# A change to a kernel

A Trainium2 kernel in raw Bass for eight cores. Each change is traced through the code before it is run; then its result is given, and at the end why.

## The inputs

From the reference program:

~~~python
kernel_name = 'mk_seq_postln_d2_jaxref_r8_5c4605'
~~~

The reference program's inputs, by name, type and shape, before any split over the cores:

~~~text
L0_attn_x: float32 [4, 1024, 128]
L0_attn_in_proj_w: float32 [4, 384, 128]
L0_attn_in_proj_b: float32 [4, 384]
L0_attn_out_proj_w: float32 [4, 128, 128]
L0_attn_out_proj_b: float32 [4, 128]
L0_attn_ffn1_w: float32 [4, 512, 128]
L0_attn_ffn1_b: float32 [4, 512]
L0_attn_ffn2_w: float32 [4, 128, 512]
L0_attn_ffn2_b: float32 [4, 128]
L0_attn_ln1_w: float32 [4, 128]
L0_attn_ln1_b: float32 [4, 128]
L0_attn_ln2_w: float32 [4, 128]
L0_attn_ln2_b: float32 [4, 128]
L0_attn_final_w: float32 [128]
L0_attn_final_b: float32 [128]
L0_ffn_w1_w: float32 [512, 128]
L0_ffn_w1_s: float32 [512]
L0_ffn_w2_w: float32 [512, 128]
L0_ffn_w2_s: float32 [512]
L0_ffn_h1_w: float32 [512, 512]
L0_ffn_h1_s: float32 [512]
L0_ffn_h2_w: float32 [512, 512]
L0_ffn_h2_s: float32 [512]
L0_ffn_w3_w: float32 [128, 512]
L0_ffn_w3_s: float32 [128]
L1_attn_Wq: float32 [128, 128]
L1_attn_bq: float32 [128]
L1_attn_Wk: float32 [128, 128]
L1_attn_bk: float32 [128]
L1_attn_Wv: float32 [128, 128]
L1_attn_bv: float32 [128]
L1_attn_Wp: float32 [128, 128]
L1_attn_bp: float32 [128]
L1_attn_lambda_q1: float32 [8, 1, 8]
L1_attn_lambda_k1: float32 [8, 1, 8]
L1_attn_lambda_q2: float32 [8, 1, 8]
L1_attn_lambda_k2: float32 [8, 1, 8]
L1_ffn_switch_w: float32 [128, 8]
L1_ffn_switch_b: float32 [8]
L1_ffn_w1: float32 [8, 128, 512]
L1_ffn_b1: float32 [8, 512]
L1_ffn_w2: float32 [8, 512, 128]
L1_ffn_b2: float32 [8, 128]
~~~

## The kernel

This version passes the check below. Parts that the changes do not touch are left out, as marked.

~~~python
import concourse.bass as bass
from concourse import mybir
from contextlib import ExitStack
import numpy as np
F32 = mybir.dt.float32
BF16 = mybir.dt.bfloat16
ALU = mybir.AluOpType
ACT = mybir.ActivationFunctionType
AX = mybir.AxisListType
CORES = 8
P = 128
B, T, D = 4, 1024, 128
LAYERS = 4
HEADS, HD = 16, 8
PAIRS = HEADS // 2
TEAM = 4
TEAMS = HEADS // TEAM
FF = 512
FT = FF // P
EXPERTS = 8
QT = T // P
HALF = T // 2
HT = HALF // P
EPS = 1e-5
SCALE = HD ** -0.5
LAMBDA_INIT = 0.8
BLOCK_TILES = ((0, 4), (4, 2), (6, 2))
NBLK = len(BLOCK_TILES)
HROWS = 64
Q_PARTS = (0, 0, 0, 1, 2, 1)
K_PARTS = (1, 2, 0, 0, 0, 1)
PART_BLOCKS = len(Q_PARTS)
PART_ROWS = PART_BLOCKS * HD
MAX_ROW = PART_ROWS + 6
EXTRA_ROWS = HROWS - PART_ROWS
ROW_BLOCKS = HROWS // HD
MASKED = -1e30
LOWEST = -3e38
LN1_W, LN1_B, LN2_W, LN2_B, BQ, BK, B1 = 0, 1, 2, 3, 4, 5, 6
N_COLS = B1 + FT
BV, BO, B2 = 0, 1, 2
# ... lines 42 to 58 stand in the diff
HIDDEN_STEPS = 1
GELU_STEPS = 2
FFN2_STEPS = 2
FFN2_ADD = 1.5
PROJ_ADD = 0.75
SPLIT_STEPS = 3.5
WRITE_STEPS = 4
NORM2 = 5
NORM4 = 6
NORM_STEP = 0.33
EARLY_FROM = 1
EARLY = 3
def token_cols(t):
    return slice((t % 4) * P, (t % 4 + 1) * P)
def tokens(b_):
    return b_.rearrange("p (t d) -> p t d", d=P)
# ... lines 75 to 81 stand in the diff
        self.first_diag = tile0 if causal else QT
        self.t0, self.st0, self.pv0 = t0, st0, pv0
# ... lines 84 to 93 stand in the diff
        self.ticks = len(self.st) // 2
        self.end = t0 + self.ticks - 1
        order = [j for j, _, _ in self.groups]
        self.last_group = [max(order.index(j) for _, _, j, _, _ in b) for b in self.st]
        self.at = {(h, j): (i, col) for i, b in enumerate(self.st) for col, h, j, _, _ in b}
        self.banks = []
        by_half = []
        for half in range(2):
            banks = []
            scores = [(r, h, kb, min(HALF, n - kb * HALF), causal and n - kb * HALF <= HALF)
                      for r in range(nt) for h in range(half, TEAM, 2)
                      for n in [(tile0 + r + 1) * P if causal else T] for kb in range((n + HALF - 1) // HALF)]
            for score in sorted(scores, key=lambda a: -a[3]):
                for b in banks:
                    col = b[-1][0] + b[-1][1][3]
                    if col + score[3] <= HALF:
                        b.append((col, score))
                        break
                else:
# ... lines 113 to 121 stand in the diff
        return slice(HROWS * (h % 2), HROWS * (h % 2 + 1))
    def first_col(self, j):
        return max(0, (j - self.first_diag) * P) if self.causal else 0
    def group_tick(self, i):
        _, after, more = self.groups[i]
        return self.t0 + (after + 1) // 2 - 1 + more
# ... lines 128 to 135 stand in the diff
class Plan:
    def __init__(self, units, pauses=()):
        self.units, self.total = units, units[-1].end + 1
        self.first, self.last = units[0].bank_ticks[0], units[-1].end + OUT_LAG + 1
        self.unit_at = {u.t0 + c: (u, c) for u in units for c in range(u.ticks)}
        ring = {g: [] for g in range(self.first, self.last + 1)}
        self.split_at, self.groups_at = {}, {}
        for u in units:
            for i in range(len(u.banks)):
                ring[u.bank_ticks[i]].append(("score", u, i))
        for u in units:
            ring[u.found + MAX_DELAY].append(("max", u, 0))
            ring[u.end + OUT_LAG].append(("out", u, 0))
            self.split_at.setdefault(u.found + 1, []).append(u)
            for i in range(len(u.groups)):
                self.groups_at.setdefault(u.group_tick(i) + PV_LAG, []).append((u, i))
        for g in pauses:
            to = g + EARLY_FROM
            for later in range(to + 1, min(to + EARLY, self.last) + 1):
                ring[to] += [a for a in ring.get(later, ()) if a[0] == "score"]
                if later in ring:
                    ring[later] = [a for a in ring[later] if a[0] != "score"]
        self.ring, self.place = {}, {}
        n = 0
        for g in range(self.first, self.last + 1):
            self.ring[g] = []
            for what, u, i in sorted(ring[g], key=lambda a: ("score", "max", "out").index(a[0])):
                self.ring[g].append((what, u, i, n))
                self.place[what, u.index, i] = n
                n += 1
class Side:
    def __init__(self, before, blk, ffn, project, final, start, pace=1.0):
        self.blk, (self.tile0, self.nt) = blk, BLOCK_TILES[blk]
        self.W = self.nt * P
        self.ffn, self.project, self.final = ffn, project, final
        self.first = project == 0 and blk == 0
        self.tiles = slice(self.tile0, self.tile0 + self.nt)
        self.cols = slice(self.tile0 * P, (self.tile0 + self.nt) * P)
        self.base = dict(before)
        norm = NORM2 if self.nt == 2 else NORM4
        self.moments_tick = NORM_STEP * self.nt
        steps = []
        if ffn is not None:
            steps += [("turn", 1, 1), ("proj", 1, PROJ_STEPS), ("norm", 0, norm), ("turn_norm", 1, TURN_STEPS)]
            steps += [(("hidden", f), 1, HIDDEN_STEPS) for f in range(FT)] + [("gelu", 0, GELU_STEPS), ("ffn2", 1, FFN2_STEPS)]
        if final:
            steps += [("norm2", 0, norm), ("sum", 0, 3), ("norm3", 0, norm)]
        if project is not None:
            steps += [("norm2", 0, norm), ("turn2", 1, TURN_STEPS), ("q", 1, 1), ("k", 1, 1), ("v", 1, 1),
                      ("split", 0, SPLIT_STEPS), ("write", 0, WRITE_STEPS)]
        self.step, item, tick = {}, before["items"], start
        for name, items, ticks in steps:
            self.step[name] = (int(np.ceil(tick)), item)
            item += items
            tick += ticks * pace
        self.norm_ticks, self.end = norm, tick
        norms = (ffn is not None) + (project is not None) + 2 * bool(final)
        made = {"items": item - before["items"], "norms": norms, "tiles": norms * self.nt, "ffn": int(ffn is not None),
                "projects": int(project is not None), "finals": int(final)}
        self.after = {k: before[k] + made[k] for k in before}
    NOTHING = {"items": 0, "norms": 0, "tiles": 0, "ffn": 0, "projects": 0, "finals": 0}
def build(nc, x_in, own_in, layer_wi, layer_wo, layer_f1, layer_f2, layer_cols, layer_rows,
# ... lines 198 to 201 left out
    with ctx:
# ... lines 203 to 210 left out
        minus_one = sb("minus_one", [P, 4, TEAM])
# ... lines 212 to 253 left out
        q_bufs = [sb(f"q_buf{i}", [P, PAIRS, nt * P], BF16) for i, (_, nt) in enumerate(BLOCK_TILES)]
# ... lines 255 to 265 left out
        all_parts = [sb(f"parts{i}", [P, 2, nt, TEAM, t0 + nt]) for i, (t0, nt) in enumerate(BLOCK_TILES)]
        neg_max = sb("neg_max", [P, 2, 4, TEAM])
        max_bf = sb("max_bf", [P, 2, 8 * TEAM], BF16)
        maxT = sb("maxT", [8 * TEAM, 2, P], BF16)
        o_sum = sb("o_sum", [P, 2, 4, TEAM, HD + 1])
        o_rec = sb("o_rec", [P, 2, 4, TEAM])
# ... lines 272 to 277 left out
        psum = ctx.enter_context(nc.psum_tensor("psum", [P, 8 * 512], F32))
# ... lines 279 to 282 left out
        def signals(stage, names):
            return {n: ctx.enter_context(nc.semaphore(f"{stage}_{n}")) for n in names.split()}
# ... lines 285 to 290 left out
        SC, SD = signals("causal", ATT + LOADED), signals("differential", ATT)
# ... lines 292 to 295 left out
        ST = signals("tern", "turned xnT gate up silu hidden h1 g1 h2 g2 w3 scaled sum" + LN)
        SM = signals("moe", "turned xnT bias_loaded loaded0 loaded1 loaded2 logits step gate hidden gelu y tmp acc stored lexp" + LN)
        def norm_begin(v, s, src, tiles, norms=0, at=0):
            for t in range(tiles):
                nc.vector.bn_stats(stats[:, at + t, :], src[:, t, :]).then_inc(s["stats"], 1)
            norm_moments(v, s, tiles, norms, at)
        def norm_moments(v, s, tiles, norms, at):
            v.wait_ge(s["stats"], tiles * (norms + 1))
            for t in range(tiles):
                nc.vector.bn_aggr(mv[:, at + t, :], stats[:, at + t, :]).then_inc(s["moments"], 1)
            v.wait_ge(s["moments"], tiles * (norms + 1))
            nc.vector.tensor_scalar(var_eps[:, at:at + tiles], mv[:, at:at + tiles, 1], EPS, None, ALU.add)\
                .then_inc(s["var"], 1)
        def norm_end(v, s, src, dst, tiles, norms=0, at=0):
            v.wait_ge(s["rstd"], norms + 1)
            for t in range(tiles):
                nc.vector.tensor_scalar(dst[:, t, :], src[:, t, :], mv[:, at + t, 0:1], rstd[:, at + t:at + t + 1],
# ... lines 313 to 316 left out
        def layer_norm_pool(g, s, tiles, norms=0, at=0):
            g.wait_ge(s["var"], norms + 1)
            nc.gpsimd.tensor_tensor(rstd[:, at:at + tiles], var_eps[:, at:at + tiles], neg_half[:, at:at + tiles], ALU.pow)\
# ... lines 320 to 323 left out
        def write_part(e, kind, part, src, cols, dst, order, signal):
            n = cols.stop - cols.start
            blocks = [i for i in range(len(order)) if order[i] == part]
            step = blocks[1] - blocks[0] if len(blocks) > 1 else 1
            e.dma_start(dst[kind, blocks[0]:blocks[-1] + 1:step, :, :, :, cols].rearrange("b d a h t -> (d a h) b t"),
                        src[:, part, 0:n].unsqueeze(1).broadcast_to([P, len(blocks), n])).then_inc(signal, 16)
# ... lines 330 to 370 left out
        def side_sync(a, sp):
# ... lines 372 to 376 left out
            if a.project is not None:
                l = a.project
                if l > 0:
                    yield a.step["v"][0]
                    for half in range(2):
                        sp.wait_ge(SC[f"q_loaded{a.blk}{half}"], 32 * l)
                        sp.wait_ge(SC[f"k_loaded{a.blk}{half}"], 32 * l)
                for part in range(3):
                    yield (a.step["v"][0] + 1, a.step["split"][0] + 2, a.step["write"][0])[part]
                    sp.wait_ge(s[("part1", "part2", "part3")[part]], 2 * b["projects"] + 2)
                    write_part(sp, 0, part, q_part, a.cols, q_rows, Q_PARTS, s["written"])
                    write_part(sp, 0, part, k_part, a.cols, k_rows, K_PARTS, s["written"])
# ... lines 389 to 393 left out
                if l > 0:
                    sp.wait_ge(SC["exp_done"], st_after[l - 1, a.blk])
                for half in range(2):
                    load_queries(sp, 0, q_bufs[a.blk], a.cols, half, SC[f"q_loaded{a.blk}{half}"])
                    load_keys(sp, 0, l % 2, a.cols, half, SC[f"k_loaded{a.blk}{half}"])
        def side_tensor(a, pe):
# ... lines 400 to 408 left out
            if a.ffn is not None:
# ... lines 410 to 412 left out
                pe.wait_ge(SC["normed"], units_after[l, a.blk])
# ... lines 414 to 439 left out
            if a.project is not None:
# ... lines 441 to 450 left out
                for o, name in enumerate("qk"):
# ... lines 452 to 461 left out
        def side_scalar(a, e):
# ... lines 463 to 480 left out
            if a.project is not None:
# ... lines 482 to 494 left out
                for full, part in ((q32, q_part), (k32, k_part)):
                    nc.scalar.activation(part[:, 0, 0:a.W], full[:, 0:a.W], ACT.Identity).then_inc(s["part1"], 1)
                for i, (full, part) in enumerate(((q32, q_part), (k32, k_part))):
                    yield a.step["split"][0] + 1 + i
                    e.wait_ge(s["rest"], 2 * b["projects"] + i + 1)
                    nc.scalar.activation(part[:, 1, 0:a.W], full[:, 0:a.W], ACT.Identity).then_inc(s["part2"], 1)
# ... lines 501 to 506 left out
        def side_gpsimd(a, g):
# ... lines 508 to 528 left out
            if a.project is not None:
                yield from side_norm_pool(a, g, which, "norm2")
                if not a.first:
                    yield from side_split(a, g, nc.gpsimd)
        def side_split(a, e, engine):
            s, b = SS, a.base
            for i, (full, part) in enumerate(((q32, q_part), (k32, k_part))):
                yield a.step["split"][0] + 0.5 * i
                e.wait_ge(s["part1"], 2 * b["projects"] + i + 1)
                engine.tensor_tensor(full[:, 0:a.W], full[:, 0:a.W], part[:, 0, 0:a.W],
                                     ALU.subtract).then_inc(s["rest"], 1)
            for i, (full, part) in enumerate(((q32, q_part), (k32, k_part))):
                yield a.step["split"][0] + 2 + 0.5 * i
                e.wait_ge(s["part2"], 2 * b["projects"] + i + 1)
                engine.tensor_tensor(part[:, 2, 0:a.W], full[:, 0:a.W], part[:, 1, 0:a.W],
# ... lines 544 to 561 left out
        def side_vector(a, v):
# ... lines 563 to 590 left out
            if a.project is not None:
                l = a.project
                if l == 0:
                    yield a.step["norm2"][0]
                    v.wait_ge(S0["x0" if a.blk == 0 else "x1"], 16)
# ... lines 596 to 614 left out
                if a.first:
                    yield from side_split(a, v, nc.vector)
        def beside(sides, part, engine):
            def all_parts():
                for a in sides:
                    yield from part(a, engine)
# ... lines 621 to 630 left out
        def attention(s, units, sides, kind):
            pauses = [a.step["gelu"][0] for a in sides if a.ffn is not None]
            plan = Plan(units, pauses)
            causal_kind = kind == 0
            queries_of = q_bufs if causal_kind else diff_bufs
            group_of = [u.pv0 + i for u in units for i in u.last_group]
            parts_of = all_parts if causal_kind else [all_parts[-1]] * 2
            ticks = range(plan.first, plan.last + 1)
# ... lines 639 to 642 left out
            def seen(b_, u, i):
                return b_[:, 0:u.st[i][-1][0] + u.st[i][-1][4]]
            with nc.Block() as block:
                @block.sync
                def _(sp):
# ... lines 648 to 652 left out
                    for g in ticks:
# ... lines 654 to 657 left out
                        for what, u, i, n in plan.ring[g]:
                            if what == "max":
                                sp.wait_ge(s["ring_free"], n + 1)
                                for h in range(2):
                                    r = HROWS * h + MAX_ROW
                                    sp.dma_start(queries_of[u.blk][r:r + 2, 2 * u.team:2 * u.team + 2, :],
                                                 maxT[4 * u.nt * h:4 * u.nt * (h + 1), u.index % 2, :])\
                                        .then_inc(s[f"max_rows{u.index % 2}"], 16)
                    run_side(float("inf"))
                    for par in range(2):
                        sp.wait_ge(s[f"max_rows{par}"], 32 * (len(units) // 2))
                @block.gpsimd
                def _(g):
                    run_side = beside(sides, side_gpsimd, g)
                    def split_max(u):
                        g.wait_ge(s["max_found"], u.index + 1)
                        if u.index >= 2:
                            g.wait_ge(s["ring_full"], plan.place["max", u.index - 2, 0] + 1)
                        nm = neg_max[:, u.index % 2, 0:u.nt].rearrange("p t (a h) -> p h a t", h=2)
                        halves = max_bf[:, u.index % 2, 0:8 * u.nt].rearrange("p (h l a t) -> p h l a t", h=2, l=2, a=2)
                        nc.gpsimd.tensor_copy(halves[:, :, 0], nm).then_inc(s["max_step"], 1)
                        g.wait_ge(s["max_step"], u.index + 1)
                        nc.gpsimd.tensor_tensor(halves[:, :, 1], nm, halves[:, :, 0],
                                                ALU.subtract).then_inc(s["max_ready"], 1)
                    def normalise(u, n):
                        p, nt, tile0 = u.index % 2, u.nt, u.tile0
                        g.wait_ge(s["ring_free"], n + 1)
                        if u is not units[-1]:
                            nc.gpsimd.tensor_tensor(o_rec[:, p, 0:nt], o_sum[:, p, 0:nt, :, HD], minus_one[:, 0:nt, :],
                                                    ALU.pow).then_inc(s["o_step"], 1)
                            g.wait_ge(s["o_step"], u.index + 1)
                        else:
                            g.wait_ge(s["o_last"], 1)
                        nc.gpsimd.tensor_tensor(
                            attn[:, tile0:tile0 + nt, TEAM * HD * u.team:TEAM * HD * (u.team + 1)]
                            .rearrange("p t (h d) -> p t h d", h=TEAM),
                            o_sum[:, p, 0:nt, :, 0:HD],
                            o_rec[:, p, 0:nt].unsqueeze(3).broadcast_to([P, nt, TEAM, HD]), ALU.mult)\
                            .then_inc(s["normed"], 1)
                    if causal_kind:
                        nc.gpsimd.memset(neg_half[:], -0.5).then_inc(S0["memset"], 1)
                        g.wait_ge(S0["memset"], 1)
                        run_side(plan.first - 1)
                        set_up_pool(g)
                        g.wait_ge(S0["memset"], MEMSETS)
                    for tick in ticks:
                        run_side(tick)
                        for u in plan.split_at.get(tick, ()):
                            split_max(u)
                        for what, u, i, n in plan.ring.get(tick - 1, ()):
                            if what == "out":
                                normalise(u, n)
                    for what, u, i, n in plan.ring[plan.last]:
                        if what == "out":
                            normalise(u, n)
                    run_side(float("inf"))
                @block.tensor
                def _(pe):
                    run_side = beside(sides, side_tensor, pe)
                    def ring(n):
                        if n >= RING:
                            pe.wait_ge(s["ring_free"], n - RING + 1)
                        return ring_bank(n)
                    def open_scores(u, i, n):
                        if i == 0 and u.team % (TEAMS // 2) == 0:
                            half = u.team // (TEAMS // 2)
                            if causal_kind:
                                pe.wait_ge(s[f"q_loaded{u.blk}{half}"], 32 * (u.layer + 1))
                                for b in range(u.blk + 1):
                                    pe.wait_ge(s[f"k_loaded{b}{half}"], 32 * (u.layer + 1))
                            else:
# ... lines 729 to 766 stand in the diff
                            if what == "score":
# ... lines 768 to 779 stand in the diff
                        if g == 0:
                            if u.index > 0:
                                pe.wait_ge(s["o_evac"], u.index)
                            if causal_kind and u.team == 0:
                                pe.wait_ge(SS["free"], values_ready[u.layer, u.blk])
                        c0 = u.first_col(j)
                        for h in range(TEAM):
                            i, col = u.at[h, j]
                            mm = nc.tensor.matmul(bank(PV_BANK)[32 * h:32 * h + HD + 1, c0:u.W],
                                                  v_augs[u.layer % 2][:, j, TEAM * u.team + h, :],
                                                  probs[:, (u.st0 + i) % PROBS, col:col + u.W - c0],
                                                  start=g == 0, stop=g == len(u.groups) - 1, skip_group_check=True)
                        mm.then_inc(s["pv_done"], 1)
                    def turn_max(u, n):
                        dst = ring(n)
                        pe.wait_ge(s["max_ready"], u.index + 1)
                        nc.tensor.transpose(dst[0:8 * u.nt, 0:P // 2].bitcast(BF16), max_bf[:, u.index % 2, 0:8 * u.nt],
                                            identb[:, :]).then_inc(s["ring_full"], 1)
                    def turn_out(u, n):
                        dst = ring(n)
                        pe.wait_ge(s["o_evac"], u.index + 1)
                        for t in range(u.nt):
                            mm = nc.tensor.transpose(dst[:, token_cols(t)], o_sb[:, u.index % 2, token_cols(t)], ident[:, :])
                        mm.then_inc(s["ring_full"], 1)
                    if causal_kind:
                        run_side(plan.first - 1)
                        pe.wait_ge(S0["memset"], MEMSETS)
                        for t in range(4):
                            nc.tensor.matmul(bank(PV_BANK)[:, token_cols(t)], zeros[:, :], zeros[:, :],
                                             start=True, stop=True)
                    for g in ticks:
                        items = plan.ring[g]
                        banks = [a for a in items if a[0] == "score"]
                        u_, c = plan.unit_at.get(g, (None, 0))
                        if u_:
                            banks += [("turned", u_, i, u_.st0 + i) for i in (2 * c, 2 * c + 1)]
                        for at in range(0, len(banks), 2):
                            fill(banks[at:at + 2])
                        for what, u, i, n in items:
                            if what == "max":
                                turn_max(u, n)
                        for u, i in plan.groups_at.get(g, ()):
                            values(u, i)
                        for what, u, i, n in items:
                            if what == "out":
                                turn_out(u, n)
                        run_side(g)
                    run_side(float("inf"))
                @block.scalar
                def _(a):
                    run_side = beside(sides, side_scalar, a)
                    def evacuate(u):
                        a.wait_ge(s["pv_done"], u.pv0 + len(u.groups))
                        if u.index >= 2:
                            a.wait_ge(s["ring_full"], plan.place["out", u.index - 2, 0] + 1)
                        nc.scalar.activation(o_sb[:, u.index % 2, 0:u.W], bank(PV_BANK)[:, 0:u.W], ACT.Identity)\
                            .then_inc(s["o_evac"], 1)
                    ended = {u.end + EVAC_LAG: u for u in units}
                    if causal_kind:
                        a.wait_ge(S0["memset"], 1)
                        nc.scalar.activation(lam_exp[:, 0, :], neg_half[:, 0:HEADS // 2], ACT.Exp)
                        run_side(plan.first - 1)
                    for g in ticks:
# ... lines 843 to 846 left out
                        for i in (2 * c, 2 * c + 1) if u else ():
                            n = u.st0 + i
# ... lines 849 to 855 left out
                def _(v):
                    run_side = beside(sides, side_vector, v)
                    def row_max(u, i, n):
                        v.wait_ge(s["ring_full"], n + 1)
                        parts = parts_of[u.blk][:, u.index % 2]
                        scores = u.banks[i]
                        col, (r, h, kb, m, _) = scores[0]
# ... lines 863 to 867 left out
                        else:
                            for col, (r, h, kb, m, _) in scores:
# ... lines 870 to 874 left out
                        if i == len(u.banks) - 1:
                            v.wait_ge(s["ring_free"], n + 1)
                            if u.index >= 2:
                                v.wait_ge(s["max_ready"], u.index - 1)
                            nc.vector.tensor_reduce(neg_max[:, u.index % 2, 0:u.nt, :],
                                                    parts, op=ALU.max,
                                                    axis=AX.X, negate=True).then_inc(s["max_found"], 1)
                    def copy_max(u, n):
                        v.wait_ge(s["ring_full"], n + 1)
                        if u.index >= 2:
                            v.wait_ge(s[f"max_rows{u.index % 2}"], 32 * (u.index // 2))
                        nc.vector.tensor_copy(maxT[0:8 * u.nt, u.index % 2, :],
                                              ring_bank(n)[0:8 * u.nt, 0:P // 2].bitcast(BF16)).then_inc(s["ring_free"], 1)
                    def copy_out(u, n):
                        v.wait_ge(s["ring_full"], n + 1)
                        if u.index >= 2:
                            v.wait_ge(s["normed"], u.index - 1)
                        src = ring_bank(n)[:, 0:u.W].rearrange("p (t h c) -> p t h c", t=u.nt, h=TEAM)
                        nc.vector.tensor_copy(o_sum[:, u.index % 2, 0:u.nt], src[:, :, :, 0:HD + 1])\
                            .then_inc(s["ring_free"], 1)
                        if u is units[-1]:
                            v.wait_ge(s["ring_free"], n + 1)
                            nc.vector.reciprocal(o_rec[:, u.index % 2, 0:u.nt], o_sum[:, u.index % 2, 0:u.nt, :, HD])\
                                .then_inc(s["o_last"], 1)
                    if causal_kind:
# ... lines 900 to 902 left out
                        run_side(plan.first - 1)
                        v.wait_ge(S0["low"], NBLK)
                    for g in ticks:
                        run_side(g)
                        for at, (what, u, i, n) in enumerate(plan.ring[g]):
                            run_side(g + at / len(plan.ring[g]))
                            if what == "score":
                                row_max(u, i, n)
                            elif what == "max":
# ... lines 912 to 915 left out
        def turned_half(a, turned, signal, dst, b0, h):
            a.wait_ge(turned, 4 * (h + 1))
            nc.scalar.activation(dst[:, h * HALF:(h + 1) * HALF], bank(b0 + h), ACT.Identity).then_inc(signal, 1)
        def tail_stage():
# ... lines 920 to 922 left out
            turned = xnT[:, HALF:T]
# ... lines 924 to 927 left out
            with nc.Block() as block:
                @block.sync
                def _(sp):
# ... lines 931 to 936 left out
                    for h in range(2):
                        for part in range(3):
                            sp.wait_ge(p[("k_part1", "k_part2", "k_part3")[part]], h + 1)
                            write_part(sp, 1, part, k_part, halves[h], k_rows, K_PARTS, p["k_written"])
                            if h == 1:
                                sp.wait_ge(p[("q_part1", "q_part2", "q_part3")[part]], 1)
                                write_part(sp, 1, part, q_part, halves[0], q_rows, Q_PARTS, p["q_written"])
# ... lines 944 to 950 left out
                def _(g):
# ... lines 952 to 956 left out
                def _(pe):
                    run_side = beside(last_sides, side_tensor, pe)
                    def turn(h):
                        for t in range(HT):
                            mm = nc.tensor.transpose(bank(TURN)[:, token_cols(t)], x[:, tiles[h].start + t, :], ident[:, :])
                        mm.then_inc(s["turned"], 1)
                    def gates(h, run):
                        pe.wait_ge(s["xnT"], (1, 2)[h])
                        for f in range(FT):
# ... lines 966 to 968 left out
                            elif h:
                                pe.wait_ge(s["g2"], FT * h)
                            for i, (w, signal) in enumerate(((tw1, s["gate"]), (tw2, s["up"]))):
                                nc.tensor.matmul(bank(2 * i + f % 2), w[:, f * P:(f + 1) * P], turned, start=True, stop=True)\
                                    .then_inc(signal, 1)
                                run(1 + 2 * f + i)
                    def layer(h, which, f, run):
# ... lines 976 to 987 left out
                    def last_layer(h, run):
# ... lines 989 to 991 left out
                        for t in range(HT):
                            to, = (b for b, (first, last) in SUMS[h] if first <= t < last)
# ... lines 994 to 1020 left out
                    for which in range(2):
                        for f in range(FT):
                            layer(0, which, f, run_side)
# ... lines 1024 to 1029 left out
                    layer(1, 0, 0, nothing)
                    layer(1, 0, 1, nothing)
                    pe.wait_ge(s["scaled"], 1)
                    project(0)
                    for which, f in [(0, f) for f in range(2, FT)] + [(1, f) for f in range(FT)]:
                        layer(1, which, f, nothing)
# ... lines 1036 to 1040 left out
                def _(a):
                    run_side = beside(last_sides, side_scalar, a)
                    count = [0]
                    def copy_turned(dst):
                        count[0] += 1
                        a.wait_ge(s["turned"], count[0])
# ... lines 1047 to 1063 left out
                    def second_part(full, part, rest, n, signal):
                        a.wait_ge(rest, n)
                        nc.scalar.activation(part[:, 1, :], full[:, :], ACT.Identity).then_inc(signal, 1)
                    copy_turned(turned)
# ... lines 1068 to 1077 left out
                    copy_turned(turned)
# ... lines 1079 to 1098 left out
                def _(v):
# ... lines 1100 to 1107 left out
                    def add_up(h):
                        for n, (b, (first, last)) in enumerate(SUMS[h]):
                            where = slice(spare[h].start + first, spare[h].start + last)
                            mine = x[:, tiles[h].start + first:tiles[h].start + last, :]
                            v.wait_ge(s["w3"], HT * h + last)
                            nc.vector.tensor_tensor(xb[:, where, :], tokens(bank(b))[:, first:last],
                                                    over_tiles(trows[:, S_W3, :], last - first), ALU.mult)\
# ... lines 1115 to 1118 left out
                            for t in range(first, last):
# ... lines 1120 to 1129 left out
                    def third_part(full, part, ready, n, signal):
                        v.wait_ge(ready, n)
                        nc.vector.tensor_tensor(part[:, 2, :], full[:, :], part[:, 1, :], ALU.subtract).then_inc(signal, 1)
# ... lines 1133 to 1177 left out
        def differential_stage():
            s = SF
            with nc.Block() as block:
                @block.gpsimd
                def _(g):
# ... lines 1183 to 1186 left out
                def _(v):
# ... lines 1188 to 1197 left out
                def _(a):
                    turned_half(a, s["attn_turned"], s["attnT"], xnT, 0, 0)
                @block.tensor
                def _(pe):
# ... lines 1202 to 1207 left out
        def experts_stage():
            s, loaded = SM, experts_loaded
            with nc.Block() as block:
                @block.sync
                def _(sp):
# ... lines 1213 to 1219 left out
                def _(g):
                    layer_norm_pool(g, s, HT)
                @block.tensor
                def _(pe):
                    turn_tensor(pe, s["turned"], x_own, HT, 0)
# ... lines 1225 to 1240 left out
                def _(a):
                    turned_half(a, s["turned"], s["xnT"], xnT, 0, 0)
# ... lines 1243 to 1252 left out
                def _(v):
# ... lines 1254 to 1325 left out
        units = make_units([(l, i, t0, nt, True) for l in range(LAYERS) for i, (t0, nt) in enumerate(BLOCK_TILES)])
        last_unit = {(u.layer, u.blk): u for u in units}
        st_after = {k: u.st0 + len(u.st) for k, u in last_unit.items()}
        pv_after = {k: u.pv0 + len(u.groups) for k, u in last_unit.items()}
        units_after = {k: u.index + 1 for k, u in last_unit.items()}
# ... lines 1331 to 1336 left out
        for l in range(LAYERS):
            for i in range(NBLK):
                start = max(sides[-1].end - 3 * (sides[-1].project is not None), last_unit[l, i].end + SIDE_LAG)
                sides.append(Side(sides[-1].after, i, l, l + 1 if l + 1 < LAYERS else None, l + 1 == LAYERS, start,
                                  SIDE_PACE))
        last_sides = [Side(sides[-2].after, NBLK - 1, LAYERS - 1, None, True, 0, LAST_PACE)]
        values_ready = {(a.project, a.blk): a.step["v"][1] + 1 for a in sides if a.project is not None}
        attention(SC, units, sides[:-1], 0)
# ... lines 1345 to 1348 left out
def kernel(**inputs):
# ... lines 1350 to 1352 left out
    bf16 = np.dtype(ml_dtypes.bfloat16)
    g = {k: np.asarray(v) for k, v in inputs.items()}
# ... lines 1355 to 1358 left out
    def spread(v):
        return np.broadcast_to(v[None], (P,) + v.shape)
    def tiles(w):
        return w.reshape(-1, P, w.shape[-1]).transpose(1, 0, 2)
    order = np.arange(D).reshape(PAIRS, 2, HD).transpose(2, 0, 1).reshape(D)
    def qkv(w_t):
        return np.concatenate([w_t[:, order], w_t[:, D + order], w_t[:, 2 * D:]], 1)
    layer_cols = np.stack([np.concatenate([
# ... lines 1367 to 1369 left out
    layer_rows = np.stack([spread(np.stack([a("in_proj_b")[i, 2 * D:], a("out_proj_b")[i], a("ffn2_b")[i]]))
                           for i in range(LAYERS)])
    tail_cols = np.concatenate([columns(g["L0_ffn_" + n]) for n in ("w1_s", "w2_s", "h1_s", "h2_s")]
                               + [columns(g["L1_attn_bq"][order]), columns(g["L1_attn_bk"][order])], 1)
    tail_rows = spread(np.stack([a("final_w"), a("final_b"), g["L0_ffn_w3_s"], g["L1_attn_bv"], g["L1_attn_bp"]]))
    lambdas = spread(np.stack([g["L1_attn_lambda_" + n][:, 0, :] for n in ("q1", "k1", "q2", "k2")]))
    pos = np.arange(T)
    ident = np.eye(P, dtype=np.float32)
    at = np.arange(P)
    eye = np.eye(HROWS, dtype=np.float32)[at % HROWS].astype(bf16)
    masked = np.where(at[:, None] > at[None, :], MASKED, 0.0)
    later = np.stack([masked.reshape(2, HROWS, P), masked.T.reshape(2, HROWS, P)])
    later = np.concatenate([later.transpose(2, 0, 1, 3)] * 2).astype(bf16)
    slopes = ((2.0 ** -(2.0 ** -(np.log2(HEADS) - 3))) ** np.arange(1, HEADS + 1)).astype(np.float32)
    q_heads = np.zeros((2, HEADS, EXTRA_ROWS, T), bf16)
    rest = slopes.copy()
    for i in range(3):
        part = rest.astype(bf16)
        q_heads[0, :, 2 * i:2 * i + 2, :] = part[:, None, None]
        rest = rest - part.astype(np.float32)
    q_extra = q_heads.reshape(2, PAIRS, 2, EXTRA_ROWS // HD, HD, T).transpose(0, 3, 4, 1, 2, 5)
    k_extra = np.zeros((EXTRA_ROWS, T), bf16)
# ... lines 1392 to 1396 left out
    halves = np.eye(2, dtype=np.float32)
    arrays = {
        "x": x_tiles[0], "own": spread(halves[0]),
        "layer_wi": np.stack([qkv(w.T) for w in a("in_proj_w")]),
        "layer_wo": a("out_proj_w").transpose(0, 2, 1),
        "layer_f1": a("ffn1_w").transpose(0, 2, 1),
        "layer_f2": np.stack([tiles(a("ffn2_w")[i].T) for i in range(LAYERS)]),
# ... lines 1404 to 1408 left out
        "diff_w": qkv(np.concatenate([g["L1_attn_Wq"].T, g["L1_attn_Wk"].T, g["L1_attn_Wv"].T], 1)),
# ... lines 1410 to 1412 left out
        "moe_w2": np.stack([tiles(g["L1_ffn_w2"][e]) for e in range(EXPERTS)]),
# ... lines 1414 to 1419 left out
    for name in arrays:
        arrays[name] = np.ascontiguousarray(arrays[name])
# ... lines 1422 to 1426 left out
    per_core = [dict(shared, in_x=np.ascontiguousarray(x_tiles[c // 2]),
                     in_own=np.ascontiguousarray(spread(halves[c % 2]))) for c in range(CORES)]
    result = run_bass_kernel_spmd(nc, per_core, core_ids=list(range(CORES)))
    o = np.stack([result.results[c]["out"] for c in range(CORES)])
    return o.transpose(0, 2, 1, 3).reshape(B, T, D)
~~~

## The check

Each version is built for the chip and then run in the instruction-level simulator with its race detector on. The run must end, and the outputs must be finite and agree with the reference within bounds. A version can fail by a data race, a semaphore race, a deadlock, NaN or inf, wrong values, a read of memory that it has not written, or a refusal by the build. The simulator fills memory that was never written with NaN and refuses most reads of bytes that still belong to an earlier tile.

## Change 1, to the kernel above

~~~diff
--- before.py
+++ after.py
@@ -42,17 +42,23 @@
 S_W1, S_W2, S_H1, S_H2, T_BQ, T_BK = 0, 4, 8, 12, 16, 17
 N_TCOLS = 18
 FIN_W, FIN_B, S_W3, T_BV, T_BP = range(5)
-LEAD = 14
+A_LEAD = 14
+A_LENGTH = 6.67
+B_LEAD = 20
+B_LENGTH = 7.3
+C_LEAD = 14
+C_LENGTH = 8
+PASS_ONE = ((A_LEAD, A_LENGTH), (B_LEAD, B_LENGTH), (C_LEAD, C_LENGTH))
 MAX_DELAY = 2
 PV_LAG = 2
 EVAC_LAG = 3
 OUT_LAG = 4
-SIDE_LAG = 6
+SIDE_LAG = 7
 RING = 3
 ST_RING = 3
 ST_BANK0, PV_BANK, SIDE_BANK = RING, RING + ST_RING, RING + ST_RING + 1
 PROBS = 12
-SIDE_PACE = 0.8
+SIDE_PACE = 0.9
 LAST_PACE = 1.1
 TURN_STEPS = 1.5
 PROJ_STEPS = 1
@@ -75,7 +81,7 @@
 def over_tiles(row, n):
     return row.unsqueeze(1).broadcast_to([P, n, row.shape[-1]])
 class Unit:
-    def __init__(self, index, layer, blk, tile0, nt, team, causal, t0, st0, pv0):
+    def __init__(self, index, layer, blk, tile0, nt, team, causal, t0, st0, pv0, first, length):
         self.index, self.layer, self.blk, self.team, self.causal = index, layer, blk, team, causal
         self.tile0, self.nt, self.W = tile0, nt, nt * P
         self.keys = tile0 + nt if causal else QT
@@ -84,10 +90,8 @@
         def piece(col, h, j):
             return col, h, j, self.first_col(j), self.W - self.first_col(j)
         if nt == 4:
-            self.st = [[piece(0, h, 0)] for h in range(TEAM)]
-            self.st += [[piece(0, h, 1), piece(3 * P, h, 3)] for h in range(TEAM)]
-            self.st += [[piece(0, h, 2), piece(2 * P, h + 2, 2)] for h in range(2)]
-            self.groups = [(0, 4, 0), (1, 8, 0), (3, 8, 1), (2, 10, 0)]
+            self.st = [[piece(0, h, j)] for j in range(self.keys) for h in range(TEAM)]
+            self.groups = [(j, TEAM * (j + 1), 0) for j in range(self.keys)]
         else:
             self.st = [[piece(0, h, j), piece(self.W, h, j + 1)] for j in range(0, self.keys, 2) for h in range(TEAM)]
             self.groups = [(j, TEAM * (j // 2 + 1), int(j % 2 and j + 1 < self.keys)) for j in range(self.keys)]
@@ -113,9 +117,14 @@
                     banks.append([(0, score)])
             by_half.append(banks)
         self.banks = [b for both in zip(*by_half) for b in both]
-        first = t0 - LEAD
-        self.bank_ticks = [first + i * self.ticks // len(self.banks) for i in range(len(self.banks))]
-        self.found = first + self.ticks - 1
+        self.bank_ticks = [int(np.floor(first + i * length / len(self.banks))) for i in range(len(self.banks))]
+        self.found = int(np.ceil(first + length)) - 1
+    def steps(self, what, i):
+        if what == "score":
+            diagonal = [ends for _, (_, _, _, _, ends) in self.banks[i]]
+        else:
+            diagonal = [j >= self.first_diag for _, _, j, _, _ in self.st[i]]
+        return [(at, part) for at, masked in enumerate(diagonal) for part in range(3 if masked else 1)]
     def place(self, h):
         return h % 2, 2 * self.team + h // 2
     def rows(self, h):
@@ -128,8 +137,11 @@
 def make_units(blocks):
     units, t0, st0, pv0 = [], 0, 0, 0
     for layer, blk, tile0, nt, causal in blocks:
+        lead, length = PASS_ONE[blk if causal else -1]
+        block_start = t0
         for team in range(TEAMS):
-            u = Unit(len(units), layer, blk, tile0, nt, team, causal, t0, st0, pv0)
+            u = Unit(len(units), layer, blk, tile0, nt, team, causal, t0, st0, pv0,
+                     block_start - lead + team * length, length)
             units.append(u)
             t0, st0, pv0 = t0 + u.ticks, st0 + len(u.st), pv0 + len(u.groups)
     return units
@@ -729,38 +741,36 @@
                                 pe.wait_ge(SPROJ[f"q_loaded{u.blk}{half}"], 32)
                                 pe.wait_ge(SPROJ[f"k_loaded{half}"], 64)
                         ring(n)
-                    def score(u, i, n, step):
-                        at, part = divmod(step, 3)
+                    def score(u, i, n, at, part, last):
                         col, (r, head, kb, m, diagonal) = u.banks[i][at]
                         half, pair, rows = *u.place(head), u.rows(head)
                         if part == 0:
                             mm = nc.tensor.matmul(ring_bank(n)[:, col:col + m], queries_of[u.blk][rows, pair, r * P:(r + 1) * P],
                                                   k_buf[rows, u.layer % 2, pair, kb * HALF:kb * HALF + m],
                                                   start=True, stop=not diagonal)
-                        elif diagonal:
+                        else:
                             first = col + m - P + (part - 1) * HROWS
                             mm = nc.tensor.matmul(ring_bank(n)[:, first:first + HROWS], later[rows, 0, part - 1, :],
                                                   eye[rows, :], start=False, stop=part == 2)
-                        if step == 3 * len(u.banks[i]) - 1 - 2 * (not diagonal):
+                        if last:
                             mm.then_inc(s["ring_full"], 1)
                     def open_turned(u, i, n):
                         if i == 0:
                             pe.wait_ge(s[f"max_rows{u.index % 2}"], 32 * (u.index // 2 + 1))
                         if n >= ST_RING:
                             pe.wait_ge(s["exp_done"], n - ST_RING + 1)
-                    def turned_scores(u, i, n, step):
-                        at, part = divmod(step, 3)
+                    def turned_scores(u, i, n, at, part, last):
                         col, head, j, c0, w = u.st[i][at]
                         half, pair, rows = *u.place(head), u.rows(head)
                         diagonal = j >= u.first_diag
                         if part == 0:
                             mm = nc.tensor.matmul(st_bank(n)[:, col:col + w], k_buf[rows, u.layer % 2, pair, j * P:(j + 1) * P],
                                                   queries_of[u.blk][rows, pair, c0:u.W], start=True, stop=not diagonal)
-                        elif diagonal:
+                        else:
                             first = col + (part - 1) * HROWS
                             mm = nc.tensor.matmul(st_bank(n)[:, first:first + HROWS], later[rows, 1, part - 1, :],
                                                   eye[rows, :], start=False, stop=part == 2)
-                        if step == 3 * len(u.st[i]) - 1 - 2 * (not diagonal):
+                        if last:
                             mm.then_inc(s["st_full"], 1)
                     def fill(banks):
                         for what, u, i, n in banks:
@@ -768,12 +778,12 @@
                                 open_scores(u, i, n)
                             else:
                                 open_turned(u, i, n)
-                        for step in range(3 * max(len((u.banks if what == "score" else u.st)[i]) for what, u, i, n in banks)):
-                            for what, u, i, n in banks:
-                                if what == "score" and step < 3 * len(u.banks[i]):
-                                    score(u, i, n, step)
-                                elif what == "turned" and step < 3 * len(u.st[i]):
-                                    turned_scores(u, i, n, step)
+                        steps = [u.steps(what, i) for what, u, i, _ in banks]
+                        wait = [0, max(0, len(steps[0]) - len(steps[-1])) if banks[0][0] == banks[-1][0] else 0]
+                        for step in range(max(w + len(a) for w, a in zip(wait, steps))):
+                            for (what, u, i, n), w, a in zip(banks, wait, steps):
+                                if 0 <= step - w < len(a):
+                                    (score if what == "score" else turned_scores)(u, i, n, *a[step - w], step - w == len(a) - 1)
                     def values(u, g):
                         j, after, _ = u.groups[g]
                         pe.wait_ge(s["exp_done"], u.st0 + after)
~~~

### Trace

1. Hunks in order.
 - Constants: `LEAD` goes; a lead and a length per block arrive in `PASS_ONE`; `SIDE_LAG` 6→7, `SIDE_PACE` 0.8→0.9.
 - `Unit.__init__`: takes `first, length`; for `nt == 4`, `self.st` and `self.groups` change, which touches `st_bank`, the `probs` slots and `exp_done`/`pv_done` counts.
 - `bank_ticks`/`found` become floor/ceil of fractions; the new method `steps` lists matmuls.
 - `make_units` computes the start of pass one.
 - `score`, `turned_scores` and `fill` emit from lists with a `last` flag, touching `ring_full`, `st_full` and the order of PE writes.

2. Turned banks of the four-tile block. `keys` is 4, so `st` has 16 single-piece banks of width 512, 384, 256 and 128, all at column 0. No bank exceeds 512 fp32. `ticks` is 8 (it was 5). `groups` is (0,4),(1,8),(2,12),(3,16). `self.at[h, j]` gives (4j+h, 0), and `seen` takes column plus width, so each exp covers exactly the piece. `values` reads `probs[..., col:col + u.W - c0]`, of width 512-128j: the same bytes. The first group, j=0, has `c0`=0 and `start=g == 0`, so it covers all columns of each quadrant before the narrower groups accumulate. No column is left unwritten.

3. Can the 12 `probs` slots lock up now that 16 banks pass through? Group j is issued on PE at t0+2j+1+2: ticks t0+3, 5, 7, 9. Bank 12 is at tick t0+6 and reuses bank 0's slot, last read by group 0 at t0+3. Bank 15 at t0+7 reuses bank 3, group 0 again. In the next unit, bank 0 at t0+8 reuses old bank 4 (group 1, t0+5), and bank 10 at t0+13 reuses old bank 14 (group 3, t0+9). The reader always precedes on PE. The exp's slot wait itself is in lines left out, but it is built from `group_of`, which follows `last_group` and now gives i//4. `wait_ge(s["exp_done"], n - ST_RING + 1)` needs banks from earlier ticks only.

4. Evacuation: the last group is at end+2, `evacuate` at end+3, `out` at end+4. The next unit's group 0 is at end+4 and waits `o_evac`. This order has no backward edge.

5. Pass-one times in layer 0. Block starts are 0, 32, 56, with a period of 88.
 - A: 10 banks per unit, first -14. Unit 3 starts at 6.01, its last bank at floor(12.013)=12, `found`=ceil(12.68)-1=12.
 - B: starts at 32-20=12, 12 banks per unit, ends 41.2.
 - C: starts at 42, 16 banks, ends 74.
 - Next A: 88-14=74.
Tick 12 holds A's last bank and B's first. The ring is filled unit by unit and the sort is stable, so unit order holds. A last bank below first+length always floors to at most `found`, so `max` follows its scores. The ticks are ints, so the dictionary keys match.

6. Does each maximum arrive before its turned scores? `turn_max` is at found+2, after the fills of that tick, so found+2 must be below t0. A: -6 against 0; unit 3, 14 against 24. B: s-11 against s; unit 3, s+11 against s+18. C: s-5 against s; unit 3, s+19 against s+24. Each is ahead.

7. Could B's longer lead overrun the two-deep buffers? `max_bf` waits the `ring_full` of max u-2, `neg_max` waits `max_ready` for u-2, and `maxT` waits `max_rows` at 32*(index//2). These are counts, independent of lead. The max rows in `queries_of` sit in the team's own pairs, so early teams do not overwrite one another. The DMA follows `ring_free` of the max item, hence all pass-one reads by that unit.

8. Next-layer inputs. A four-tile side is 35.5 steps, 31.95 ticks at 0.9; a two-tile side is 33.5 steps, 30.15 ticks. Side A: 31+7=38 to 69.95, `write` at 67, pass one at 74. Side B: 66.95 to 97.1, `write` at 94, pass one at 100. Side C: about 94.1 to 124.25, `write` at 121, pass one at 130. The former schedule had C at `write` 105 against pass one 106, so these gaps are wider. The load's own yield is in lines left out. The next A side starts at 126=38+88, so nothing drifts.

9. Pauses pull scores at most three ticks early. Gelu of A is at 51, of B at 79, of C at 106; the pulled ticks 53–55, 81–83, 108–110 lie inside C's, A's and B's pass one, past their first banks and so past `q_loaded`. In layer 3, side B's gelu is near 343 and `plan.last` is 356, so `ring[to]` exists.

10. Side against ring at one tick. Vector runs its side before its items, while PE runs its side after. `PROJ_ADD` .75 with m items in the tick leaves at least 0.75m processed, and PE needs only m-3 freed; up to twelve items is safe, and the pulled tick holds about eight. ffn2 can now fall on the pulled tick (52), but its vector add has `FFN2_ADD` 1.5. Sync waits part2 at split+2, with scalar at split+1 and +2; `write` lies at least three ticks after split, with gpsimd at 2.5. A slower pace spreads these further.

11. `fill`. Can a second bank finish first and increment `ring_full` for the wrong bank? For a like pair, `wait[1]=max(0, len0-len1)`. With lengths 3 and 1, the second starts at step 2 and both end in step 2, the first emitted first. With 1 and 3 the second ends later. Mixed pairs use separate semaphores. The Trainium skill (TensorE page) says matmuls start and complete in program order, so the counts hold. A single bank gives `zip` one entry and wait 0.

12. Does interleaving break accumulation or row tiles? `steps` gives parts 0,1,2 of one piece before the next piece, so a later `start=True` in the bank clears only bits of a finished piece (the PSUM page describes that clearing). Each score bank holds heads of one parity and each A turned bank holds one head, so one row tile writes each bank. The tuple unpackings match five fields; differential units have `first_diag`=QT and yield one part each. The `last` flag lands on the last real matmul.

13. Differential units take `PASS_ONE[-1]`: lead 14, length 8, which equals the former first tick if their blocks have two tiles, as `parts_of` suggests. `LEAD` has no other printed use; lines 1331–1336 are left out and not guessed at.

14. Weighing. No fault was found on the printed lines. The riskiest new access is the 16-bank reuse of `probs`; the group ticks of step 3, with `values` waiting `exp_done` and exp keyed by `group_of`, close it. The increment order is closed by the `wait` offset. What remains is a hidden side yield or a hidden `LEAD` use. The forecast is a pass.

Verdict before the run: it passes the check (chance of passing: 87 in 100).

### Result

The version passed the check. It also gave the right result on a Trainium2 chip.

## Why change 1 passed

A near version failed with a data race:

~~~text
PsumBankConflict: PSUM bank conflict (core 0): DVE READ(psum) and the earlier PE WRITE(psum) both use PSUM bank 0, partitions 0-31, and nothing orders them: the earlier instruction is PE instruction #65 and engine DVE is only synchronized with PE instructions through #62.
Prior Instruction I-1253 :  PE Matmult out=[dt.float32@psum_set+448:[[4096, 128], [1, 64]]] in=[dt.bfloat16@eye_set+4096:[[64, 64], [1, 64]], dt.bfloat16@later_set+32896:[[512, 64], [1, 128]]] start_tensor_calc=False stop_tensor_calc=True tile_size=(64, 128) tile_position=(64, 0)  update:S[causal_ring_full]++1
[cut]
~~~

From that version to this one (the hunks that bear on the fault; 2 others are left out):

~~~diff
--- before.py
+++ after.py
@@ -120,4 +120,10 @@
         self.bank_ticks = [int(np.floor(first + i * length / len(self.banks))) for i in range(len(self.banks))]
         self.found = int(np.ceil(first + length)) - 1
+    def steps(self, what, i):
+        if what == "score":
+            diagonal = [ends for _, (_, _, _, _, ends) in self.banks[i]]
+        else:
+            diagonal = [j >= self.first_diag for _, _, j, _, _ in self.st[i]]
+        return [(at, part) for at, masked in enumerate(diagonal) for part in range(3 if masked else 1)]
     def place(self, h):
         return h % 2, 2 * self.team + h // 2
@@ -736,6 +742,5 @@
                                 pe.wait_ge(SPROJ[f"k_loaded{half}"], 64)
                         ring(n)
-                    def score(u, i, n, step):
-                        at, part = divmod(step, 3)
+                    def score(u, i, n, at, part, last):
                         col, (r, head, kb, m, diagonal) = u.banks[i][at]
                         half, pair, rows = *u.place(head), u.rows(head)
@@ -744,9 +749,9 @@
                                                   k_buf[rows, u.layer % 2, pair, kb * HALF:kb * HALF + m],
                                                   start=True, stop=not diagonal)
-                        elif diagonal:
+                        else:
                             first = col + m - P + (part - 1) * HROWS
                             mm = nc.tensor.matmul(ring_bank(n)[:, first:first + HROWS], later[rows, 0, part - 1, :],
                                                   eye[rows, :], start=False, stop=part == 2)
-                        if step == 3 * len(u.banks[i]) - 1 - 2 * (not diagonal):
+                        if last:
                             mm.then_inc(s["ring_full"], 1)
                     def open_turned(u, i, n):
@@ -775,10 +779,10 @@
                             else:
                                 open_turned(u, i, n)
-                        for step in range(3 * max(len((u.banks if what == "score" else u.st)[i]) for what, u, i, n in banks)):
-                            for what, u, i, n in banks:
-                                if what == "score" and step < 3 * len(u.banks[i]):
-                                    score(u, i, n, step)
-                                elif what == "turned" and step < 3 * len(u.st[i]):
-                                    turned_scores(u, i, n, step)
+                        steps = [u.steps(what, i) for what, u, i, _ in banks]
+                        wait = [0, max(0, len(steps[0]) - len(steps[-1])) if banks[0][0] == banks[-1][0] else 0]
+                        for step in range(max(w + len(a) for w, a in zip(wait, steps))):
+                            for (what, u, i, n), w, a in zip(banks, wait, steps):
+                                if 0 <= step - w < len(a):
+                                    (score if what == "score" else turned_scores)(u, i, n, *a[step - w], step - w == len(a) - 1)
                     def values(u, g):
                         j, after, _ = u.groups[g]
~~~

The weak spot is the order of `ring_full` increments when one `fill` holds two score banks of unequal length. The vector engine's `v.wait_ge(s["ring_full"], n + 1)` only counts, so bank n must finish before bank n+1. That rule comes from the code.

With `A_LENGTH = 6.67`, unit 0's last bank (n=9) is at floor(-14 + 9·0.667) = -8, and unit 1's first (n=10) is at floor(-7.33) = -8. Bank 9 holds two masked 256-wide pieces, so 6 matmuls; bank 10 holds one 512-wide piece, so 3.

The near version's loop starts both at step 0. Bank 10 increments at step 2, bank 9 at step 5, three PE instructions later. This fits the message: synchronized through #62, conflict with #65. The column also fits, 256+256-128+64 = 448, as do the odd head's `tile_position=(64, 0)` and PSUM bank 0 for n=9 (likely, since `ring_bank` is left out).

Here `wait = [0, max(0, len(steps[0]) - len(steps[-1])) ...]` delays bank 10 by 3. Both end at step 5, bank 9 emitted first, and the TensorE page says matmuls complete in program order. In the kernel before the change, `i * self.ticks // len(self.banks)` gave two banks per tick, one per parity and of equal length; score banks pulled together kept those pairs.

The trace in hindsight. The forecast was right. Step 11 decided it: it asked whether the second bank could increment first and closed that with `wait` and PE completion order. Step 5 had found a mixed tick, "Tick 12 holds A's last bank and B's first", but the trace did not carry its lengths, 6 and 1, into step 11, nor test tick -8 with 6 and 3.

No step that decided the forecast is false, but the comparison in step 8, "so these gaps are wider", holds only against the former one-tick gap of C. Like for like, A's gap from `write` to pass one shrank from 11 ticks (51 to 62) to 7, and B's shrank too. Step 14 ranked the `probs` reuse above the increment order, which is where the near version broke.

Step 3 leaned on the unprinted exp slot wait, step 8 on an unprinted load yield, and step 13 on a guess about the differential blocks and on lines 1331–1336. The pass settles those for this build, and the correct chip run agrees.

To carry over. When a schedule change lets work items of unequal length share an interleaved issue loop and one counting semaphore, list the lengths of each new pair and check that the final increments still come in the order the waits assume.
